# A change to a kernel

A Trainium2 kernel in Tile for eight cores. Each change is traced through the code before it is run; then its result is given, and at the end why.

## The reference

~~~python
import numpy as np
import jax
import jax.numpy as jnp
def _softmax(x, axis=-1):
    return jax.nn.softmax(x, axis=axis)
def _gelu(x):
    return jax.nn.gelu(x, approximate=True)
def _silu(x):
    return jax.nn.silu(x)
def _sigmoid(x):
    return jax.nn.sigmoid(x)
def _layernorm(x, axis=-1, eps=1e-05):
    m = jnp.mean(x, axis=axis, keepdims=True)
    v = jnp.var(x, axis=axis, keepdims=True)
    return (x - m) / jnp.sqrt(v + eps)
def _scatter_add(tgt, idx, src, axis=0):
    return tgt.at[idx].add(src)
def _segment_sum(src, seg, n):
    return jax.ops.segment_sum(src, seg, n)
kernel_name = 'mk_macaron_d1_jaxref_r8_10ee32'
def setup_float32(seed: int=0):
    np.random.seed(seed)
    _w = jnp.asarray
    def _L0_attn_setup():
        import jax, jax.numpy as jnp
        import numpy as np
        HEADS = 16
        DIM_HEAD = 64
        B, T, C = (4, 256, 128)
        def apply_rope(x):
            d = x.shape[-1]
            seq_len = x.shape[1]
            inv_freq = 1.0 / 10000.0 ** (jnp.arange(0, d, 2, dtype=jnp.float32) / d)
            pos = jnp.arange(seq_len, dtype=jnp.float32)
            ang = pos[:, None] * inv_freq[None, :]
            sin = jnp.sin(ang)[None]
            cos = jnp.cos(ang)[None]
            x1, x2 = (x[..., 0::2], x[..., 1::2])
            rot = jnp.stack([x1 * cos - x2 * sin, x1 * sin + x2 * cos], axis=-1)
            return rot.reshape(x.shape)
        key = jax.random.key(0)
        ks = jax.random.split(key, 6)
        inner = HEADS * DIM_HEAD
        w = 0.02
        return {'x': jax.random.normal(ks[0], (B, T, C), dtype=jnp.float32), 'Wq': jax.random.normal(ks[1], (C, inner), dtype=jnp.float32) * w, 'Wk': jax.random.normal(ks[2], (C, inner), dtype=jnp.float32) * w, 'Wv': jax.random.normal(ks[3], (C, inner), dtype=jnp.float32) * w, 'Wo': jax.random.normal(ks[4], (inner, C), dtype=jnp.float32) * w, 'bo': jnp.zeros((C,), dtype=jnp.float32)}
    _L0_attn_in = _L0_attn_setup()
    def _L0_ffn_setup():
        import jax, jax.numpy as jnp
        import numpy as np
        B, S, D = (4, 256, 128)
        E, F = (8, 512)
        key = jax.random.key(0)
        ks = jax.random.split(key, 5)
        x = jax.random.normal(ks[0], (B, S, D), dtype=jnp.float32)
        switch_w = jax.random.normal(ks[1], (D, E), dtype=jnp.float32) * D ** (-0.5)
        switch_b = jnp.zeros((E,), dtype=jnp.float32)
        w1 = jax.random.normal(ks[2], (E, D, F), dtype=jnp.float32) * D ** (-0.5)
        b1 = jnp.zeros((E, F), dtype=jnp.float32)
        w2 = jax.random.normal(ks[3], (E, F, D), dtype=jnp.float32) * F ** (-0.5)
        b2 = jnp.zeros((E, D), dtype=jnp.float32)
        return {'x': x, 'switch_w': switch_w, 'switch_b': switch_b, 'w1': w1, 'b1': b1, 'w2': w2, 'b2': b2}
    _L0_ffn_in = _L0_ffn_setup()
    _d = {'L0_attn_x': _L0_attn_in['x'], 'L0_attn_Wq': _L0_attn_in['Wq'], 'L0_attn_Wk': _L0_attn_in['Wk'], 'L0_attn_Wv': _L0_attn_in['Wv'], 'L0_attn_Wo': _L0_attn_in['Wo'], 'L0_attn_bo': _L0_attn_in['bo'], 'L0_ffn_switch_w': _L0_ffn_in['switch_w'], 'L0_ffn_switch_b': _L0_ffn_in['switch_b'], 'L0_ffn_w1': _L0_ffn_in['w1'], 'L0_ffn_b1': _L0_ffn_in['b1'], 'L0_ffn_w2': _L0_ffn_in['w2'], 'L0_ffn_b2': _L0_ffn_in['b2']}
    _x0 = _d['L0_attn_x']
    _d['L0_attn_x'] = jax.random.normal(jax.random.fold_in(jax.random.key(0), 1), (8, 512, 128), dtype=_x0.dtype)
    del _x0
    return _d
def reference_float32(L0_attn_x, L0_attn_Wq, L0_attn_Wk, L0_attn_Wv, L0_attn_Wo, L0_attn_bo, L0_ffn_switch_w, L0_ffn_switch_b, L0_ffn_w1, L0_ffn_b1, L0_ffn_w2, L0_ffn_b2):
    def _L0_attn_ref(x, Wq, Wk, Wv, Wo, bo):
        import jax, jax.numpy as jnp
        import numpy as np
        HEADS = 16
        DIM_HEAD = 64
        B, T, C = (4, 256, 128)
        def apply_rope(x):
            d = x.shape[-1]
            seq_len = x.shape[1]
            inv_freq = 1.0 / 10000.0 ** (jnp.arange(0, d, 2, dtype=jnp.float32) / d)
            pos = jnp.arange(seq_len, dtype=jnp.float32)
            ang = pos[:, None] * inv_freq[None, :]
            sin = jnp.sin(ang)[None]
            cos = jnp.cos(ang)[None]
            x1, x2 = (x[..., 0::2], x[..., 1::2])
            rot = jnp.stack([x1 * cos - x2 * sin, x1 * sin + x2 * cos], axis=-1)
            return rot.reshape(x.shape)
        b, t, c = x.shape
        h, d = (HEADS, DIM_HEAD)
        scale = d ** (-0.5)
        def split_heads(z):
            return z.reshape(b, t, h, d).transpose(0, 2, 1, 3).reshape(b * h, t, d)
        q = split_heads(x @ Wq)
        k = split_heads(x @ Wk)
        v = split_heads(x @ Wv)
        q = apply_rope(q)
        k = apply_rope(k)
        sim = jnp.einsum('bid,bjd->bij', q, k) * scale
        causal = jnp.tril(jnp.ones((t, t), dtype=bool))
        sim = jnp.where(causal[None], sim, -jnp.inf)
        attn = jax.nn.softmax(sim, axis=-1)
        out = jnp.einsum('bij,bjd->bid', attn, v)
        out = out.reshape(b, h, t, d).transpose(0, 2, 1, 3).reshape(b, t, h * d)
        return out @ Wo + bo
    def _L0_ffn_ref(x, switch_w, switch_b, w1, b1, w2, b2):
        import jax, jax.numpy as jnp
        import numpy as np
        B, S, D = (4, 256, 128)
        E, F = (8, 512)
        b, s, d = x.shape
        t = x.reshape(-1, d)
        logits = t @ switch_w + switch_b
        route_prob = jax.nn.softmax(logits, axis=-1)
        route_prob_max = jnp.max(route_prob, axis=-1)
        routes = jnp.argmax(route_prob, axis=-1)
        out = jnp.zeros_like(t)
        n_experts = w1.shape[0]
        for e in range(n_experts):
            h = jax.nn.gelu(t @ w1[e] + b1[e])
            y = h @ w2[e] + b2[e]
            mask = (routes == e)[:, None]
            out = jnp.where(mask, y, out)
        out = out * route_prob_max[:, None]
        return out.reshape(b, s, d)
    x = L0_attn_x
    x = x + 0.5 * _L0_ffn_ref(_layernorm(x, axis=-1), L0_ffn_switch_w, L0_ffn_switch_b, L0_ffn_w1, L0_ffn_b1, L0_ffn_w2, L0_ffn_b2)
    x = x + _L0_attn_ref(_layernorm(x, axis=-1), L0_attn_Wq, L0_attn_Wk, L0_attn_Wv, L0_attn_Wo, L0_attn_bo)
    x = x + 0.5 * _L0_ffn_ref(_layernorm(x, axis=-1), L0_ffn_switch_w, L0_ffn_switch_b, L0_ffn_w1, L0_ffn_b1, L0_ffn_w2, L0_ffn_b2)
    return x
_drawn_inputs = setup_float32
def setup_float32(seed=0):
    import zlib
    import numpy as np
    out = dict(_drawn_inputs(seed))
    spreads = {'L0_attn_bo': (0.0, 0.1),
     'L0_ffn_switch_b': (0.0, 0.1),
     'L0_ffn_b1': (0.0, 0.297),
     'L0_ffn_b2': (0.0, 0.1)}
    factors = {'L0_attn_Wq': 8.0, 'L0_attn_Wk': 8.0, 'L0_attn_Wv': 3.143, 'L0_attn_Wo': 2.935}
    for name, (base, spread) in spreads.items():
        noise = np.random.default_rng([zlib.crc32(name.encode()), seed]).standard_normal(out[name].shape)
        drawn = base * np.exp(spread * noise) if base else spread * noise
        out[name] = jnp.asarray(drawn.astype(out[name].dtype))
    for name, factor in factors.items():
        out[name] = (out[name] * factor).astype(out[name].dtype)
    return out
def setup_inputs():
    return {k: jnp.asarray(v).astype(jnp.bfloat16) for k, v in setup_float32(0).items()}
def reference(**inputs):
    out = reference_float32(**{k: v.astype(jnp.float32) for k, v in inputs.items()})
    return jax.tree.map(lambda v: v.astype(jnp.bfloat16), out)
~~~

## The kernel

This version passes the check below. Parts that the changes do not touch are left out, as marked.

~~~python
import numpy as np
import ml_dtypes
import concourse.bass as bass
import concourse.tile as tile
from concourse import mybir
from concourse.libnrt import get_dma_mask_from_physical, logical_to_physical_core_id, CoreAddress
BF = mybir.dt.bfloat16
F32 = mybir.dt.float32
ALU = mybir.AluOpType
ACTF = mybir.ActivationFunctionType
AX = mybir.AxisListType
ENG = mybir.EngineType
def input_shard_spec():
    return {"L0_attn_x": (("core_a", "core_b", "hbm"), None, None)}
def _consts():
    bf = ml_dtypes.bfloat16
    f = 1.0 / 10000.0 ** (np.arange(0, 64, 2, dtype=np.float64) / 64)
    ang = np.arange(512)[None, :] * f[:, None]
    C = np.tile(np.cos(ang), (4, 1))
    S = np.tile(np.sin(ang), (4, 1))
    rope = np.stack([C, S], 1).astype(bf)
    return rope
def kernel(tc, ins, outs):
# ... lines 24 to 27 left out
    with (
        tc.sbuf_pool(name="const", bufs=1) as cp,
        tc.sbuf_pool(name="work", bufs=1) as wp,
        tc.sbuf_pool(name="dbl", bufs=2) as dp,
        tc.sbuf_pool(name="xep", bufs=6) as xp,
        tc.psum_pool(name="pbig", bufs=2) as pb,
        tc.psum_pool(name="pffn", bufs=2) as pf,
        tc.psum_pool(name="psml", bufs=2) as ps,
    ):
        xin = cp.tile([128, 4, 128], BF, name="xin")
# ... lines 38 to 40 left out
        sw = cp.tile([128, 8], BF, name="sw")
        nc.sync.dma_start(out=sw[:], in_=ins["L0_ffn_switch_w"][:, :])
        small = cp.tile([128, 16], BF, name="small")
        nc.vector.memset(small[:], 0.0)
        nc.scalar.dma_start(out=small[0:1, 0:8], in_=ins["L0_ffn_switch_b"][:].rearrange("(o e) -> o e", o=1))
        idt = cp.tile([128, 128], BF, name="idt")
        nc.vector.memset(idt[:], 1.0)
        nc.gpsimd.affine_select(idt[:], idt[:], pattern=[[1, 128]], compare_op=ALU.is_equal, fill=0.0, base=0, channel_multiplier=-1)
        ident = idt[:]
        selt = cp.tile([128, 128], BF, name="selt")
# ... lines 51 to 53 left out
        w8t = cp.tile([128, 8], F32, name="w8t")
        nc.gpsimd.iota(w8t[:], pattern=[[-1, 8]], base=8, channel_multiplier=0, allow_small_or_imprecise_dtypes=True)
        w8 = w8t[:]
        w8pt = cp.tile([128, 1], F32, name="w8pt")
        nc.gpsimd.iota(w8pt[:], pattern=[[0, 1]], base=8, channel_multiplier=-1, allow_small_or_imprecise_dtypes=True)
        w8p = w8pt[:]
        warm = cp.tile([128, 1], F32, name="warm")
        nc.vector.memset(warm[:], 0.0)
        nc.scalar.activation(warm[:], warm[:], ACTF.Gelu_apprx_tanh)
        w1 = cp.tile([128, 8, 512], BF, name="w1")
# ... lines 64 to 66 left out
        b1 = cp.tile([128, 512], BF, name="b1")
        b2 = cp.tile([128, 128], BF, name="b2")
# ... lines 69 to 72 left out
        w2 = cp.tile([128, 8, 4, 128], BF, name="w2")
        w2v = ins["L0_ffn_w2"].rearrange("e (p k) d -> p e k d", k=4)
        for q in range(2):
            nc.sync.dma_start(out=w2[:, 4 * q:4 * q + 4], in_=w2v[:, 4 * q:4 * q + 4])
        wqk = cp.tile([128, 2, 1024], BF, name="wqk")
        nc.sync.dma_start(out=wqk[:, 0, :], in_=ins["L0_attn_Wq"][:, :])
        nc.sync.dma_start(out=wqk[:, 1, :], in_=ins["L0_attn_Wk"][:, :])
        rope = cp.tile([128, 2, 512], BF, name="rope")
        nc.sync.dma_start(out=rope[:], in_=rope_d[:, :, :])
        wv = cp.tile([128, 1024], BF, name="wv")
        nc.sync.dma_start(out=wv[:], in_=ins["L0_attn_Wv"][:, :])
        wo = cp.tile([128, 8, 128], BF, name="wo")
        nc.sync.dma_start(out=wo[:], in_=ins["L0_attn_Wo"].rearrange("(k p) d -> p k d", p=128))
        bo = cp.tile([128, 128], BF, name="bo")
        nc.sync.dma_start(out=bo[:], in_=ins["L0_attn_bo"][:].rearrange("(o d) -> o d", o=1).broadcast_to([128, 128]))
        b2h = cp.tile([128, 128], BF, name="b2h")
        nc.gpsimd.tensor_scalar(b2h[:], b2[:], 0.5, None, op0=ALU.mult)
        F16 = mybir.dt.float16
        CAP = 128
        upt = cp.tile([128, 128], BF, name="upt")
        nc.vector.memset(upt[:], 1.0)
        nc.gpsimd.affine_select(upt[:], upt[:], pattern=[[1, 128]], compare_op=ALU.is_ge, fill=0.0, base=-1, channel_multiplier=-1)
        ones = cp.tile([128, 128], BF, name="ones")
        nc.vector.memset(ones[:], 1.0)
        iota = cp.tile([128, 8 * CAP], F16, name="iota")
        nc.gpsimd.iota(iota[:], pattern=[[1, 8 * CAP]], base=1, channel_multiplier=0, allow_small_or_imprecise_dtypes=True)
        base1 = cp.tile([128, 4, 8], F32, name="base1")
        nc.gpsimd.iota(base1[:], pattern=[[0, 4], [CAP, 8]], base=1, channel_multiplier=0, allow_small_or_imprecise_dtypes=True)
        slcol = cp.tile([128, 8], F32, name="slcol")
        nc.gpsimd.iota(slcol[:], pattern=[[CAP, 8]], base=1, channel_multiplier=1, allow_small_or_imprecise_dtypes=True)
        id16 = cp.tile([128, 128], F16, name="id16")
        nc.gpsimd.tensor_copy(id16[:], ident)
        ehot = cp.tile([128, 8 * CAP], BF, name="ehot")
        nc.gpsimd.memset(ehot[:], 1.0)
        nc.gpsimd.affine_select(ehot[:], ehot[:], pattern=[[1, 8 * CAP]], compare_op=ALU.is_ge, fill=0.0, base=0, channel_multiplier=-CAP)
        nc.gpsimd.affine_select(ehot[:], ehot[:], pattern=[[-1, 8 * CAP]], compare_op=ALU.is_ge, fill=0.0, base=CAP - 1, channel_multiplier=CAP)
        recv = cp.tile([128, 8, 4, 128], BF, name="recv")
        vx = [cp.tile([128, 16, 65], BF, name=f"vx{i}") for i in range(4)]
        for i in range(4):
            nc.gpsimd.memset(vx[i][:, :, 64:65], 1.0)
        nc.gpsimd.memset(recv[:], 0.0)
        I32 = mybir.dt.int32
        def run(g):
            for _ in g:
                pass
        def layernorm(x, key, tag="s", xn=None):
            n = len(x)
            st = wp.tile([128, n, 6], F32, name=f"st{key}")
            mv = wp.tile([128, n, 2], F32, name=f"mv{key}")
            rs = wp.tile([128, n], F32, name=f"rs{key}")
            if xn is None:
                xn = wp.tile([128, n, 128], BF, name=f"xn{key}")
# ... lines 125 to 127 left out
            vv = wp.tile([128, n], F32, name=f"vv{key}")
            nv = wp.tile([128, n], F32, name=f"nv{key}")
            tt = wp.tile([128, n], F32, name=f"tt{key}")
# ... lines 131 to 140 left out
            tp = ps.tile([128, n, 128], BF, name=f"tp{key}", tag=tag)
            for i in range(n):
                nc.tensor.transpose(tp[:, i, :], xn[:, i, :], ident)
            xnT = wp.tile([128, n, 128], BF, name=f"xnT{key}")
            nc.vector.tensor_copy(xnT[:], tp[:])
            return xnT
        def moe_tiles(key):
            return {"xn": wp.tile([128, 4, 128], BF, name=f"mxn{key}", tag="mxn"), "m": wp.tile([128, 4, 8], BF, name=f"mm{key}", tag="mm"),
                    "gh": wp.tile([128, 4], F32, name=f"mgh{key}", tag="mgh"), "key": key}
        def route(x, lo, mt):
# ... lines 151 to 154 left out
            lg = ps.tile([128, n, 8], F32, name=f"lg{key}", tag="s")
# ... lines 156 to 158 left out
            mx = wp.tile([128, n, 1], F32, name=f"mx{key}")
            nc.vector.tensor_reduce(mx[:].rearrange("p n o -> p (n o)"), lg[:], axis=AX.X, op=ALU.max)
            mxb = mx[:].broadcast_to([128, n, 8])
            v = wp.tile([128, n, 8], F32, name=f"v{key}")
            nc.vector.tensor_tensor(v[:], lg[:], mxb, op=ALU.is_equal)
            nc.vector.tensor_tensor(v[:], v[:], w8t[:].rearrange("p (o e) -> p o e", o=1).broadcast_to([128, n, 8]), op=ALU.mult)
            vm = wp.tile([128, n, 1], F32, name=f"vm{key}")
            nc.vector.tensor_reduce(vm[:].rearrange("p n o -> p (n o)"), v[:], axis=AX.X, op=ALU.max)
            nc.vector.tensor_tensor(mt["m"][:, lo:lo + n], v[:], vm[:].broadcast_to([128, n, 8]), op=ALU.is_equal)
            z = wp.tile([128, n, 8], F32, name=f"z{key}")
            nc.vector.tensor_tensor(z[:], lg[:], mxb, op=ALU.subtract)
            yield
            th = wp.tile([128, n, 8], F32, name=f"th{key}")
            nc.scalar.activation(th[:], z[:], ACTF.Tanh, scale=0.5)
            def gate():
                td = wp.tile([128, n, 8], F32, name=f"td{key}")
                nc.vector.tensor_scalar(td[:], th[:], -1.0, 1.0, op0=ALU.mult, op1=ALU.add)
                nc.vector.reciprocal(td[:], td[:])
                nc.vector.scalar_tensor_tensor(td[:], th[:], 1.0, td[:], op0=ALU.add, op1=ALU.mult)
                sm = wp.tile([128, n], F32, name=f"sm{key}")
                nc.vector.tensor_reduce(sm[:], td[:], axis=AX.X, op=ALU.add)
                nc.vector.reciprocal(sm[:], sm[:])
                nc.vector.tensor_scalar(mt["gh"][:, lo:lo + n], sm[:], 0.5, None, op0=ALU.mult)
            mt[f"gate{lo}"] = gate
            yield
        oks = cp.tile([128, 2], F32, name="oks")
        def moe(x, xo, mt, idx):
            key = mt["key"]
            m = mt["m"]
            cum = ps.tile([128, 4, 8], F32, name=f"cum{key}", tag="s")
            nc.tensor.matmul(cum[:], lhsT=upt[:], rhs=m[:], start=True, stop=False, skip_group_check=True)
            for j in range(3):
                nc.tensor.matmul(cum[:, j + 1:4], lhsT=ones[:], rhs=m[:, j:j + 1].broadcast_to([128, 3 - j, 8]), start=False, stop=(j == 2), skip_group_check=True)
            a = wp.tile([128, 4, 8], F32, name=f"ca{key}")
            nc.vector.scalar_tensor_tensor(a[:], cum[:], float(CAP), m[:], op0=ALU.is_lt, op1=ALU.mult)
            b = wp.tile([128, 4, 8], F32, name=f"cb{key}")
            nc.vector.tensor_tensor(b[:], cum[:], base1[:], op=ALU.add)
            nc.vector.tensor_tensor(b[:], b[:], a[:], op=ALU.mult)
            sl = wp.tile([128, 4], F32, name=f"sl{key}")
            nc.vector.tensor_reduce(sl[:], b[:], axis=AX.X, op=ALU.add)
            pm = [wp.tile([128, 8 * CAP], BF, name=f"pm{key}{i}", tag=f"pm{i}") for i in range(4)]
            for i in range(4):
                nc.vector.tensor_scalar(pm[i][:], iota[:], sl[:, i:i + 1], None, op0=ALU.is_equal)
            xp_ = pb.tile([128, 2, 512], F32, name=f"xd{key}", tag="b")
            for i in range(4):
                for half in range(2):
                    nc.tensor.matmul(xp_[:, half, :], lhsT=mt["xn"][:, i, :], rhs=pm[i][:, 512 * half:512 * half + 512], start=(i == 0), stop=(i == 3))
            xe = wp.tile([128, 2, 512], BF, name=f"mxe{key}", tag="mxe")
            nc.scalar.copy(xe[:, 0], xp_[:, 0])
            nc.vector.tensor_copy(xe[:, 1], xp_[:, 1])
            xef = xe[:].rearrange("p a s -> p (a s)")
            yield
            slh = wp.tile([128, 4], F16, name=f"slh{key}")
            nc.vector.tensor_copy(slh[:], sl[:])
            sb_ = ps.tile([128, 4, 128], F32, name=f"slb{key}", tag="s")
            for i in range(4):
                nc.tensor.matmul(sb_[:, i, :], lhsT=slh[:, i:i + 1].broadcast_to([128, 128]), rhs=id16[:], start=True, stop=True)
            slb = wp.tile([128, 512], F16, name=f"slbs{key}", tag="slbs")
            nc.vector.tensor_copy(slb[:], sb_[:].rearrange("p i t -> p (i t)"))
            nc.vector.tensor_reduce(oks[:, idx:idx + 1], a[:].rearrange("p i e -> p (i e)"), axis=AX.X, op=ALU.add)
            pt = [wp.tile([128, 512], BF, name=f"pt_{key}{e}", tag=f"pT{e}") for e in range(8)]
            hss = [wp.tile([128, 4, 256], BF, name=f"mhs{key}{q}", tag=f"mhs{q}") for q in range(4)]
            for q in range(4):
                hb = pb.tile([128, 4, 256], F32, name=f"mh{key}{q}", tag="b")
                for u in range(2):
                    e = 2 * q + u
                    for k in range(4):
                        nc.tensor.matmul(hb[:, k, 128 * u:128 * u + 128], lhsT=w1[:, e, k::4], rhs=xef[:, CAP * e:CAP * e + CAP],
                                         start=(u == 0 and k % 2 == 0), stop=False, skip_group_check=True)
                for k in range(4):
                    nc.tensor.matmul(hb[:, k, :], lhsT=b1[:, k::4], rhs=ehot[:, 256 * q:256 * q + 256], start=False, stop=True, skip_group_check=True)
                nc.scalar.activation(hss[q][:], hb[:], ACTF.Gelu_apprx_tanh)
                for u in range(2):
                    e = 2 * q + u
                    nc.vector.tensor_scalar(pt[e][:], slb[:], slcol[:, e:e + 1], None, op0=ALU.is_equal)
            yield
            for g in [k for k in mt if k.startswith("gate")]:
                mt[g]()
            comb = ps.tile([128, 4, 128], F32, name=f"comb{key}", tag="s")
            ys = [wp.tile([128, 2, 128], BF, name=f"mys{key}{q}", tag=f"mys{q}") for q in range(4)]
            def back(q):
                for u in range(2):
                    e = 2 * q + u
                    for i in range(4):
                        nc.tensor.matmul(comb[:, i, :], lhsT=pt[e][:, 128 * i:128 * i + 128], rhs=ys[q][:, u, :],
                                         start=(e == 0 and i == 0), stop=(e == 7), skip_group_check=True)
            for q in range(4):
                y = pf.tile([128, 2, 128], F32, name=f"my{key}{q}", tag="f")
                for u in range(2):
                    e = 2 * q + u
                    for k in range(4):
                        nc.tensor.matmul(y[:, u, :], lhsT=hss[q][:, k, 128 * u:128 * u + 128], rhs=w2[:, e, k, :], start=(k == 0), stop=False)
                    nc.tensor.matmul(y[:, u, :], lhsT=ehot[:, CAP * e:CAP * e + CAP], rhs=b2[:], start=False, stop=True)
                nc.vector.tensor_copy(ys[q][:], y[:])
                if q:
                    back(q - 1)
            back(3)
            for i in range(4):
                nc.vector.scalar_tensor_tensor(xo[i], comb[:, i, :], mt["gh"][:, i:i + 1], x[i], op0=ALU.mult, op1=ALU.add)
            yield
        def ffn(x, xo, key, solo, st=None):
            st = {} if st is None else st
            xnT = layernorm(x, key)
            xnTf = xnT[:].rearrange("p i t -> p (i t)")
            yield
            lg = ps.tile([128, 2, 8], F32, name=f"lg{key}", tag="s")
            for i in range(2):
                nc.tensor.matmul(lg[:, i, :], lhsT=xnT[:, i, :], rhs=sw[:], start=True, stop=False)
                nc.tensor.matmul(lg[:, i, :], lhsT=row0, rhs=small[:, 0:8], start=False, stop=True)
            mx = wp.tile([128, 2], F32, name=f"mx{key}")
            nc.vector.tensor_reduce(mx[:], lg[:], axis=AX.X, op=ALU.max)
            v = wp.tile([128, 2, 8], F32, name=f"v{key}")
            for i in range(2):
                nc.vector.scalar_tensor_tensor(v[:, i, :], lg[:, i, :], mx[:, i:i + 1], w8, op0=ALU.is_equal, op1=ALU.mult)
            vm = wp.tile([128, 2], BF, name=f"vm{key}")
            nc.vector.tensor_reduce(vm[:], v[:], axis=AX.X, op=ALU.max)
            eb = ps.tile([128, 2, 128], F32, name=f"eb{key}", tag="s")
            for i in range(2):
                nc.tensor.matmul(eb[:, i, :], lhsT=vm[:, i:i + 1].broadcast_to([128, 128]), rhs=ident, start=True, stop=True)
            ebs = wp.tile([128, 256], BF, name=f"ebs{key}")
            nc.vector.tensor_copy(ebs[:], eb[:].rearrange("p i t -> p (i t)"))
            mT = wp.tile([128, 256], BF, name=f"mT{key}")
            nmx = wp.tile([128, 2], F32, name=f"nmx{key}")
            nc.vector.tensor_scalar(nmx[:], mx[:], -0.5, None, op0=ALU.mult)
            th = wp.tile([128, 2, 8], F32, name=f"th{key}")
            for i in range(2):
                nc.scalar.activation(th[:, i, :], lg[:, i, :], ACTF.Tanh, bias=nmx[:, i:i + 1], scale=0.5)
            td = wp.tile([128, 2, 8], F32, name=f"td{key}")
            nc.vector.tensor_scalar(td[:], th[:], -1.0, 1.0, op0=ALU.mult, op1=ALU.add)
            nc.vector.reciprocal(td[:], td[:])
            nc.vector.scalar_tensor_tensor(td[:], th[:], 1.0, td[:], op0=ALU.add, op1=ALU.mult)
            sm = wp.tile([128, 2], F32, name=f"sm{key}")
            nc.vector.tensor_reduce(sm[:], td[:], axis=AX.X, op=ALU.add)
            yield
            if solo:
                hb = pb.tile([128, 4, 256], F32, name=f"h{key}", tag="b")
                hh = [hb[:, 2 * u:2 * u + 2] for u in range(2)]
            else:
                hh = [pf.tile([128, 2, 256], F32, name=f"h{key}{u}", tag="f")[:] for u in range(2)]
            for ep in range(4):
                for u in range(2):
                    e = 2 * ep + u
                    xe = xp.tile([128, 256], BF, name=f"xe{key}{e}", tag="xe")
                    nc.vector.scalar_tensor_tensor(xe[:], ebs[:], float(8 - e), xnTf, op0=ALU.is_equal, op1=ALU.mult)
                    for k in range(4):
                        nc.tensor.matmul(hh[k // 2][:, k % 2, :], lhsT=w1[:, e, k::4], rhs=xe[:], start=(e == 0 and k % 2 == 0), stop=False, skip_group_check=True)
                yield
            nc.vector.tensor_scalar(mT[:], ebs[:], w8p, None, op0=ALU.is_equal)
            mTf = mT[:]
            for k in range(4):
                nc.tensor.matmul(hh[k // 2][:, k % 2, :], lhsT=b1[:, k::4], rhs=mTf, start=False, stop=True, skip_group_check=True)
            if not st:
                st["hs"] = wp.tile([128, 4, 256], BF, name=f"hs{key}")
                st["gm"] = wp.tile([128, 2, 8], F32, name=f"gm{key}")
                st["acc"] = wp.tile([128, 2, 128], F32, name=f"acc{key}")
            hs, gm, acc = st["hs"], st["gm"], st["acc"]
            for u in range(2):
                nc.scalar.activation(hs[:, 2 * u:2 * u + 2, :], hh[u], ACTF.Gelu_apprx_tanh)
            gt = wp.tile([128, 2], F32, name=f"gt{key}")
            nc.vector.reciprocal(gt[:], sm[:])
            gh = wp.tile([128, 2], F32, name=f"gh{key}")
            nc.vector.tensor_scalar(gh[:], gt[:], 0.5, None, op0=ALU.mult)
            vmf = wp.tile([128, 2], F32, name=f"vmf{key}")
            nc.vector.tensor_copy(vmf[:], vm[:])
            for i in range(2):
                nc.vector.tensor_scalar(gm[:, i, :], v[:, i, :], vmf[:, i:i + 1], gh[:, i:i + 1], op0=ALU.is_equal, op1=ALU.mult)
            bsel = ps.tile([128, 2, 128], F32, name=f"bs{key}", tag="s")
            for i in range(2):
                nc.tensor.matmul(bsel[:, i, :], lhsT=mT[:, 128 * i:128 * i + 128], rhs=b2h[:], start=True, stop=True)
            for i in range(2):
                nc.vector.scalar_tensor_tensor(acc[:, i, :], bsel[:, i, :], gt[:, i:i + 1], x[i], op0=ALU.mult, op1=ALU.add)
            yield
            for i in range(2):
                for half in range(2):
                    if solo and (key == "f0" or i == 1):
                        y = pb.tile([128, 2, 4, 128], F32, name=f"y{key}{i}{half}", tag="b")[:, 0]
                    else:
                        y = pf.tile([128, 4, 128], F32, name=f"y{key}{i}{half}", tag="f")[:]
                    for k in range(4):
                        nc.tensor.matmul(y, lhsT=hs[:, k, 128 * i:128 * i + 128],
                                         rhs=w2[:, 4 * half:4 * half + 4, k, :], start=(k == 0), stop=(k == 3))
                    for e in range(4 * half, 4 * half + 4):
                        dst = xo[i] if e == 7 else acc[:, i, :]
                        nc.vector.scalar_tensor_tensor(dst, y[:, e % 4, :], gm[:, i, e:e + 1], acc[:, i, :], op0=ALU.mult, op1=ALU.add)
                    yield
        rks = {}
        xbs = [cp.tile([128, 2, 128], F32, name=f"xb{h}") for h in range(2)]
        rct = cp.tile([128, 4, 16], F32, name="rct")
        def attn(x, xo, hf, slow=False):
            if slow:
                for _ in ():
                    yield
            aT = layernorm(x, f"a{hf}{int(slow)}", "s")
            aTf = aT[:].rearrange("p i t -> p (i t)")
            xb = xbs[hf]
            for i in range(2):
                nc.gpsimd.tensor_tensor(xb[:, i, :], x[i], bo[:], op=ALU.add)
            at = [] if slow else [wp.tile([128, 1024], BF, name=f"at{hf}{i}") for i in range(2)]
            def proj(g):
                pq = pb.tile([128, 2, 2, 256], F32, name=f"pq{hf}{g}{int(slow)}", tag="b")
                for z in range(2):
                    for par in range(2):
                        nc.tensor.matmul(pq[:, z, par, :], lhsT=wqk[:, z, 256 * g + par:256 * g + 256:2], rhs=aTf, start=True, stop=True)
                qs = dp.tile([128, 4, 256], BF, name=f"qs{hf}{g}{int(slow)}", tag="qs")
                nc.scalar.copy(qs[:], pq[:].rearrange("p z a t -> p (z a) t"))
                t1 = dp.tile([128, 2, 2, 256], BF, name=f"t1{hf}{g}{int(slow)}", tag="t1")
                t2 = dp.tile([128, 2, 2, 256], BF, name=f"t2{hf}{g}{int(slow)}", tag="t2")
                Cb = rope[:, 0:1, 256 * hf:256 * hf + 256].broadcast_to([128, 4, 256])
                Sb = rope[:, 1:2, 256 * hf:256 * hf + 256].broadcast_to([128, 4, 256])
                nc.vector.tensor_tensor(t1[:].rearrange("p z a t -> p (z a) t"), qs[:], Cb, op=ALU.mult)
                nc.vector.tensor_tensor(t2[:].rearrange("p z a t -> p (z a) t"), qs[:], Sb, op=ALU.mult)
                r = wp.tile([128, 2, 2, 256], BF, name=f"r{hf}{g}{int(slow)}", tag=f"r{hf}{g}")
                nc.vector.tensor_tensor(r[:, :, 0, :], t1[:, :, 0, :], t2[:, :, 1, :], op=ALU.subtract)
                (nc.gpsimd if g >= 2 else nc.vector).tensor_tensor(r[:, :, 1, :], t2[:, :, 0, :], t1[:, :, 1, :], op=ALU.add)
                rks[hf, g] = r
            def vproj(i):
                pv = pb.tile([128, 16, 64], F32, name=f"pv{hf}{i}{int(slow)}", tag="b")
                for half in range(2):
                    nc.tensor.matmul(pv[:, 8 * half:8 * half + 8, :], lhsT=aT[:, i, :], rhs=wv[:, 512 * half:512 * half + 512], start=True, stop=True)
                nc.scalar.copy(vx[2 * hf + i][:, :, 0:64], pv[:])
            def scores(g):
# ... lines 380 to 385 left out
                for bi, bank in enumerate(banks):
                    w = sum(b[2] for b in bank)
                    scs = [pb.tile([128, 2, 512], F32, name=f"sc{hf}{g}{pr}{bi}", tag="b") for pr in range(2)]
# ... lines 389 to 396 left out
                    for pr in range(2):
                        pt = dp.tile([128, 2, w], BF, name=f"pt{hf}{g}{pr}{bi}", tag=f"pt{pr}{bi}")
# ... lines 399 to 404 left out
            def pvout(g, loc):
                for i in range(2):
                    it = 2 * hf + i
                    o = ps.tile([128, 4, 65], F32, name=f"o{hf}{g}{i}", tag="s")
                    for hh in range(4):
                        for j in range(it + 1):
                            pt, e = loc[hh // 2, j]
                            c0 = e - 256 + 128 * i
                            nc.tensor.matmul(o[:, hh, :], lhsT=pt[:, hh % 2, c0:c0 + 128], rhs=vx[j][:, 4 * g + hh, :],
                                             start=(j == 0), stop=(j == it))
                    rc = rct[:, it, 4 * g:4 * g + 4]
                    nc.vector.reciprocal(rc, o[:, :, 64])
                    nc.vector.tensor_tensor(at[i][:, 256 * g:256 * g + 256].rearrange("p (h d) -> p h d", h=4), o[:, :, 0:64],
                                            rc.rearrange("p (h o) -> p h o", o=1).broadcast_to([128, 4, 64]), op=ALU.mult)
# ... lines 419 to 427 left out
            yield
            prev = None
            for g in range(4):
                loc = scores(g)
# ... lines 432 to 436 left out
                if g + 2 < 4:
                    proj(g + 2)
                    yield
                if prev is not None:
                    pvout(g - 1, prev)
                    yield
# ... lines 443 to 445 left out
            fin = [wout(at[i][:], xb[:, i, :], xo[i], f"{hf}{i}") for i in range(2)]
            for f in fin:
                next(f)
            yield
            for f in fin:
                run(f)
            yield
        def wout(a, xbi, dst, key):
            aTs = dp.tile([128, 8, 128], BF, name=f"aTs{key}", tag="aTs")
            tp = ps.tile([128, 8, 128], BF, name=f"otp{key}", tag="s")
            for k in range(8):
                nc.tensor.transpose(tp[:, k, :], a[:, 128 * k:128 * k + 128], ident)
            nc.scalar.copy(aTs[:], tp[:])
            yield
            op = ps.tile([128, 128], F32, name=f"op{key}", tag="s")
            for k in range(8):
                nc.tensor.matmul(op[:], lhsT=aTs[:, k, :], rhs=wo[:, k, :], start=(k == 0), stop=(k == 7))
            nc.vector.tensor_tensor(dst, op[:], xbi, op=ALU.add)
        flag = cp.tile([1, 1], I32, name="flag")
        def guard():
            rv = rct[:].rearrange("p a b -> p (a b)")
            cl = wp.tile([128, 64], F32, name="g_cl")
            nc.vector.tensor_scalar(cl[:], rv, 1e-25, 1e25, op0=ALU.max, op1=ALU.min)
            nc.vector.tensor_tensor(cl[:], cl[:], rv, op=ALU.is_equal)
            rd = wp.tile([128, 1], F32, name="g_rd")
            nc.vector.tensor_reduce(rd[:], cl[:], axis=AX.X, op=ALU.add)
            for k in range(2):
                nc.vector.tensor_tensor(rd[:], rd[:], oks[:, k:k + 1], op=ALU.add)
            rb = wp.tile([128, 1], BF, name="g_rb")
            nc.vector.tensor_copy(rb[:], rd[:])
            fp = ps.tile([1, 1], F32, name="g_fp", tag="s")
            nc.tensor.matmul(fp[:], lhsT=rb[:], rhs=vx[0][:, 0, 64:65], start=True, stop=True)
            nc.vector.tensor_copy(flag[:], fp[:])
        def slow_attn():
            atl = wp.tile([128, 4, 1024], BF, name="atl")
            mng = wp.tile([128, 4, 512], BF, name="mng")
            nc.gpsimd.memset(mng[:], 0.0)
            nc.gpsimd.affine_select(mng[:], mng[:], pattern=[[128, 4], [-1, 512]], compare_op=ALU.is_ge, fill=-1e30, base=0, channel_multiplier=1)
            for g in range(4):
                kst = wp.tile([128, 2, 2, 512], BF, name=f"kst{g}", tag="kst")
                for h in range(2):
                    nc.vector.tensor_copy(kst[:, :, :, 256 * h:256 * h + 256], rks[h, g][:])
                vst = wp.tile([128, 4, 4, 65], BF, name=f"vst{g}", tag="vst")
                for j in range(4):
                    nc.vector.tensor_copy(vst[:, j], vx[j][:, 4 * g:4 * g + 4, :])
                with tc.For_i(0, 4, 1) as i:
                    qst = wp.tile([128, 2, 128], BF, name=f"qst{g}", tag="qst")
                    nc.vector.tensor_copy(qst[:], kst[:, 0, :, bass.ds(i * 128, 128)])
                    atst = wp.tile([128, 4, 64], BF, name=f"atst{g}", tag="atst")
                    for hd in range(4):
                        hp = 32 * hd
                        sc = ps.tile([128, 512], F32, name=f"sl_sc{g}{hd}", tag="s")
                        for par in range(2):
                            nc.tensor.matmul(sc[:], lhsT=qst[hp:hp + 32, par, :], rhs=kst[hp:hp + 32, 1, par, :], start=(par == 0), stop=(par == 1), tile_position=(hp, 0))
                        ms = wp.tile([128, 512], F32, name=f"sl_ms{g}{hd}", tag="sl_ms")
                        nc.vector.tensor_tensor(ms[:], sc[:], mng[:, bass.ds(i, 1), :].rearrange("p o t -> p (o t)"), op=ALU.add)
                        nm = wp.tile([128, 1], F32, name=f"sl_nm{g}{hd}", tag="sl_nm")
                        nc.vector.tensor_reduce(nm[:], ms[:], axis=AX.X, op=ALU.max)
                        nc.vector.tensor_scalar(nm[:], nm[:], -0.125, None, op0=ALU.mult)
                        pp = wp.tile([128, 512], BF, name=f"sl_pp{g}{hd}", tag="sl_pp")
                        dn = wp.tile([128, 1], F32, name=f"sl_dn{g}{hd}", tag="sl_dn")
                        nc.scalar.activation(pp[:], ms[:], ACTF.Exp, bias=nm[:], scale=0.125, accum_out=dn[:])
                        nc.vector.reciprocal(dn[:], dn[:])
                        tp = ps.tile([128, 4, 128], BF, name=f"sl_tp{g}{hd}", tag="s")
                        for j in range(4):
                            nc.tensor.transpose(tp[:, j, :], pp[:, 128 * j:128 * j + 128], ident)
                        pT = wp.tile([128, 4, 128], BF, name=f"sl_pT{g}{hd}", tag="sl_pT")
                        nc.vector.tensor_copy(pT[:], tp[:])
                        o = ps.tile([128, 64], F32, name=f"sl_o{g}{hd}", tag="s")
                        for j in range(4):
                            nc.tensor.matmul(o[:], lhsT=pT[:, j, :], rhs=vst[:, j, hd, 0:64], start=(j == 0), stop=(j == 3))
                        nc.vector.tensor_scalar(atst[:, hd, :], o[:], dn[:], None, op0=ALU.mult)
                    nc.vector.tensor_copy(atl[:, bass.ds(i, 1), 256 * g:256 * g + 256].rearrange("p o d -> p (o d)"), atst[:].rearrange("p h d -> p (h d)"))
            x2l = wp.tile([128, 4, 128], F32, name="x2l")
            xbl = wp.tile([128, 4, 128], F32, name="xbl")
            for h in range(2):
                nc.gpsimd.tensor_copy(xbl[:, 2 * h:2 * h + 2], xbs[h][:])
            with tc.For_i(0, 4, 1) as i:
                sat = wp.tile([128, 1024], BF, name="sl_at")
                nc.vector.tensor_copy(sat[:], atl[:, bass.ds(i, 1)].rearrange("p o d -> p (o d)"))
                sxb = wp.tile([128, 128], F32, name="sl_xb")
                nc.vector.tensor_copy(sxb[:], xbl[:, bass.ds(i, 1)].rearrange("p o d -> p (o d)"))
                sx = wp.tile([128, 128], F32, name="sl_x2")
                run(wout(sat[:], sxb[:], sx[:], "sl"))
                nc.vector.tensor_copy(x2l[:, bass.ds(i, 1)].rearrange("p o d -> p (o d)"), sx[:])
            return x2l
        def slow():
            def dense(src, dst):
                with tc.For_i(0, 2, 1) as h:
                    sx = wp.tile([128, 2, 128], F32, name="sl_sx" + dst.name, tag="sl_sx")
                    nc.vector.tensor_copy(sx[:], src[:, bass.ds(h * 2, 2)])
                    sy = wp.tile([128, 2, 128], F32, name="sl_sy" + dst.name, tag="sl_sy")
                    run(ffn([sx[:, i, :] for i in range(2)], [sy[:, i, :] for i in range(2)], "sl" + dst.name, True))
                    nc.vector.tensor_copy(dst[:, bass.ds(h * 2, 2)], sy[:])
            x1l = wp.tile([128, 4, 128], F32, name="x1l")
            dense(xin, x1l)
            for h in range(2):
                run(attn([x1l[:, 2 * h + i, :] for i in range(2)], None, h, True))
            x2l = slow_attn()
            yl = wp.tile([128, 4, 128], F32, name="yl")
            dense(x2l, yl)
            for h in range(2):
                nc.vector.tensor_copy(parts[h][:], yl[:, 2 * h:2 * h + 2])
        x0 = [xin[:, i, :] for i in range(4)]
        x1 = [cp.tile([128, 128], F32, name=f"x1{i}")[:] for i in range(4)]
        x2 = [cp.tile([128, 128], F32, name=f"x2{i}")[:] for i in range(4)]
        parts = [cp.tile([128, 2, 128], BF, name=f"mine{h}") for h in range(2)]
        mine = [parts[i // 2][:, i % 2, :] for i in range(4)]
        def weave(gens, order):
            for c in order:
                next(gens[c], None)
        def steps(g, n):
            for _ in range(n):
                next(g)
        with tc.collective(replica_groups=[list(range(8))], shared_outs=[recv[:]], sems=2) as cc:
            mf = moe_tiles("f")
            run(route(x0, 0, mf))
# ... lines 563 to 602 left out
~~~

## The check

Each version is built for the chip and then run in the instruction-level simulator with its race detector on. The run must end, and the outputs must be finite and agree with the reference within bounds. A version can fail by a data race, a semaphore race, a deadlock, NaN or inf, wrong values, a read of memory that it has not written, or a refusal by the build. The simulator fills memory that was never written with NaN and refuses most reads of bytes that still belong to an earlier tile. Tile gives a tile its slot at its first write; tiles of one tag take their slots in the order in which the code first writes them, while other ready work may be reordered; a deadlock over slots is found when the kernel is built.

## Change 1, to the kernel above

~~~diff
--- before.py
+++ after.py
@@ -29,9 +29,8 @@
         tc.sbuf_pool(name="const", bufs=1) as cp,
         tc.sbuf_pool(name="work", bufs=1) as wp,
         tc.sbuf_pool(name="dbl", bufs=2) as dp,
-        tc.sbuf_pool(name="xep", bufs=6) as xp,
-        tc.psum_pool(name="pbig", bufs=2) as pb,
-        tc.psum_pool(name="pffn", bufs=2) as pf,
+        tc.sbuf_pool(name="xep", bufs=3) as xp,
+        tc.psum_pool(name="pbig", bufs=3) as pb,
         tc.psum_pool(name="psml", bufs=2) as ps,
     ):
         xin = cp.tile([128, 4, 128], BF, name="xin")
@@ -88,7 +87,8 @@
         b2h = cp.tile([128, 128], BF, name="b2h")
         nc.gpsimd.tensor_scalar(b2h[:], b2[:], 0.5, None, op0=ALU.mult)
         F16 = mybir.dt.float16
-        CAP = 128
+        CAP = 192
+        NB = 8 * CAP // 128
         upt = cp.tile([128, 128], BF, name="upt")
         nc.vector.memset(upt[:], 1.0)
         nc.gpsimd.affine_select(upt[:], upt[:], pattern=[[1, 128]], compare_op=ALU.is_ge, fill=0.0, base=-1, channel_multiplier=-1)
@@ -98,8 +98,8 @@
         nc.gpsimd.iota(iota[:], pattern=[[1, 8 * CAP]], base=1, channel_multiplier=0, allow_small_or_imprecise_dtypes=True)
         base1 = cp.tile([128, 4, 8], F32, name="base1")
         nc.gpsimd.iota(base1[:], pattern=[[0, 4], [CAP, 8]], base=1, channel_multiplier=0, allow_small_or_imprecise_dtypes=True)
-        slcol = cp.tile([128, 8], F32, name="slcol")
-        nc.gpsimd.iota(slcol[:], pattern=[[CAP, 8]], base=1, channel_multiplier=1, allow_small_or_imprecise_dtypes=True)
+        slcol = cp.tile([128, NB], F32, name="slcol")
+        nc.gpsimd.iota(slcol[:], pattern=[[128, NB]], base=1, channel_multiplier=1, allow_small_or_imprecise_dtypes=True)
         id16 = cp.tile([128, 128], F16, name="id16")
         nc.gpsimd.tensor_copy(id16[:], ident)
         ehot = cp.tile([128, 8 * CAP], BF, name="ehot")
@@ -199,13 +199,14 @@
             pm = [wp.tile([128, 8 * CAP], BF, name=f"pm{key}{i}", tag=f"pm{i}") for i in range(4)]
             for i in range(4):
                 nc.vector.tensor_scalar(pm[i][:], iota[:], sl[:, i:i + 1], None, op0=ALU.is_equal)
-            xp_ = pb.tile([128, 2, 512], F32, name=f"xd{key}", tag="b")
+            xd = [pb.tile([128, 2, 512], F32, name=f"xd{key}{z}", tag="b") for z in range(2)]
             for i in range(4):
-                for half in range(2):
-                    nc.tensor.matmul(xp_[:, half, :], lhsT=mt["xn"][:, i, :], rhs=pm[i][:, 512 * half:512 * half + 512], start=(i == 0), stop=(i == 3))
-            xe = wp.tile([128, 2, 512], BF, name=f"mxe{key}", tag="mxe")
-            nc.scalar.copy(xe[:, 0], xp_[:, 0])
-            nc.vector.tensor_copy(xe[:, 1], xp_[:, 1])
+                for c in range(3):
+                    nc.tensor.matmul(xd[c // 2][:, c % 2, :], lhsT=mt["xn"][:, i, :], rhs=pm[i][:, 512 * c:512 * c + 512], start=(i == 0), stop=(i == 3))
+            xe = wp.tile([128, 3, 512], BF, name=f"mxe{key}", tag="mxe")
+            nc.scalar.copy(xe[:, 0], xd[0][:, 0])
+            nc.vector.tensor_copy(xe[:, 1], xd[0][:, 1])
+            nc.scalar.copy(xe[:, 2], xd[1][:, 0])
             xef = xe[:].rearrange("p a s -> p (a s)")
             yield
             slh = wp.tile([128, 4], F16, name=f"slh{key}")
@@ -216,39 +217,37 @@
             slb = wp.tile([128, 512], F16, name=f"slbs{key}", tag="slbs")
             nc.vector.tensor_copy(slb[:], sb_[:].rearrange("p i t -> p (i t)"))
             nc.vector.tensor_reduce(oks[:, idx:idx + 1], a[:].rearrange("p i e -> p (i e)"), axis=AX.X, op=ALU.add)
-            pt = [wp.tile([128, 512], BF, name=f"pt_{key}{e}", tag=f"pT{e}") for e in range(8)]
-            hss = [wp.tile([128, 4, 256], BF, name=f"mhs{key}{q}", tag=f"mhs{q}") for q in range(4)]
-            for q in range(4):
-                hb = pb.tile([128, 4, 256], F32, name=f"mh{key}{q}", tag="b")
-                for u in range(2):
-                    e = 2 * q + u
-                    for k in range(4):
-                        nc.tensor.matmul(hb[:, k, 128 * u:128 * u + 128], lhsT=w1[:, e, k::4], rhs=xef[:, CAP * e:CAP * e + CAP],
-                                         start=(u == 0 and k % 2 == 0), stop=False, skip_group_check=True)
+            pt = [wp.tile([128, 512], BF, name=f"pt_{key}{z}", tag=f"pT{z}") for z in range(NB)]
+            hss = [wp.tile([128, 4, CAP], BF, name=f"mhs{key}{e}", tag=f"mhs{e}") for e in range(8)]
+            nb = 0
+            for e in range(8):
+                hb = pb.tile([128, 4, 256], F32, name=f"mh{key}{e}", tag="b")
                 for k in range(4):
-                    nc.tensor.matmul(hb[:, k, :], lhsT=b1[:, k::4], rhs=ehot[:, 256 * q:256 * q + 256], start=False, stop=True, skip_group_check=True)
-                nc.scalar.activation(hss[q][:], hb[:], ACTF.Gelu_apprx_tanh)
-                for u in range(2):
-                    e = 2 * q + u
-                    nc.vector.tensor_scalar(pt[e][:], slb[:], slcol[:, e:e + 1], None, op0=ALU.is_equal)
+                    nc.tensor.matmul(hb[:, k, 0:CAP], lhsT=w1[:, e, k::4], rhs=xef[:, CAP * e:CAP * e + CAP], start=True, stop=False)
+                    nc.tensor.matmul(hb[:, k, 0:CAP], lhsT=b1[:, k::4], rhs=ehot[:, CAP * e:CAP * e + CAP], start=False, stop=True)
+                nc.scalar.activation(hss[e][:], hb[:, :, 0:CAP], ACTF.Gelu_apprx_tanh)
+                while nb < NB * (e + 1) // 8:
+                    nc.vector.tensor_scalar(pt[nb][:], slb[:], slcol[:, nb:nb + 1], None, op0=ALU.is_equal)
+                    nb += 1
             yield
             for g in [k for k in mt if k.startswith("gate")]:
                 mt[g]()
             comb = ps.tile([128, 4, 128], F32, name=f"comb{key}", tag="s")
-            ys = [wp.tile([128, 2, 128], BF, name=f"mys{key}{q}", tag=f"mys{q}") for q in range(4)]
+            ys = [wp.tile([128, 3, 128], BF, name=f"mys{key}{q}", tag=f"mys{q}") for q in range(4)]
             def back(q):
-                for u in range(2):
-                    e = 2 * q + u
+                for z in range(3 * q, 3 * q + 3):
                     for i in range(4):
-                        nc.tensor.matmul(comb[:, i, :], lhsT=pt[e][:, 128 * i:128 * i + 128], rhs=ys[q][:, u, :],
-                                         start=(e == 0 and i == 0), stop=(e == 7), skip_group_check=True)
+                        nc.tensor.matmul(comb[:, i, :], lhsT=pt[z][:, 128 * i:128 * i + 128], rhs=ys[q][:, z % 3, :],
+                                         start=(z == 0 and i == 0), stop=(z == NB - 1), skip_group_check=True)
             for q in range(4):
-                y = pf.tile([128, 2, 128], F32, name=f"my{key}{q}", tag="f")
-                for u in range(2):
+                y = pb.tile([128, 3, 128], F32, name=f"my{key}{q}", tag="b")
+                for (z, p0, p1, u, s0) in ((0, 0, 128, 0, 0), (1, 0, 64, 0, 128), (1, 64, 128, 1, 0), (2, 0, 128, 1, 64)):
                     e = 2 * q + u
                     for k in range(4):
-                        nc.tensor.matmul(y[:, u, :], lhsT=hss[q][:, k, 128 * u:128 * u + 128], rhs=w2[:, e, k, :], start=(k == 0), stop=False)
-                    nc.tensor.matmul(y[:, u, :], lhsT=ehot[:, CAP * e:CAP * e + CAP], rhs=b2[:], start=False, stop=True)
+                        nc.tensor.matmul(y[p0:p1, z, :], lhsT=hss[e][:, k, s0:s0 + p1 - p0], rhs=w2[:, e, k, :], start=(k == 0), stop=False,
+                                         tile_position=(0, p0), skip_group_check=True)
+                for z in range(3):
+                    nc.tensor.matmul(y[:, z, :], lhsT=ehot[:, 384 * q + 128 * z:384 * q + 128 * z + 128], rhs=b2[:], start=False, stop=True, skip_group_check=True)
                 nc.vector.tensor_copy(ys[q][:], y[:])
                 if q:
                     back(q - 1)
@@ -294,7 +293,7 @@
                 hb = pb.tile([128, 4, 256], F32, name=f"h{key}", tag="b")
                 hh = [hb[:, 2 * u:2 * u + 2] for u in range(2)]
             else:
-                hh = [pf.tile([128, 2, 256], F32, name=f"h{key}{u}", tag="f")[:] for u in range(2)]
+                raise NotImplementedError
             for ep in range(4):
                 for u in range(2):
                     e = 2 * ep + u
@@ -308,9 +307,9 @@
             for k in range(4):
                 nc.tensor.matmul(hh[k // 2][:, k % 2, :], lhsT=b1[:, k::4], rhs=mTf, start=False, stop=True, skip_group_check=True)
             if not st:
-                st["hs"] = wp.tile([128, 4, 256], BF, name=f"hs{key}")
+                st["hs"] = wp.tile([128, 4, 256], BF, name=f"hs{key}", tag="d_hs")
                 st["gm"] = wp.tile([128, 2, 8], F32, name=f"gm{key}")
-                st["acc"] = wp.tile([128, 2, 128], F32, name=f"acc{key}")
+                st["acc"] = wp.tile([128, 2, 128], F32, name=f"acc{key}", tag="d_acc")
             hs, gm, acc = st["hs"], st["gm"], st["acc"]
             for u in range(2):
                 nc.scalar.activation(hs[:, 2 * u:2 * u + 2, :], hh[u], ACTF.Gelu_apprx_tanh)
@@ -330,10 +329,7 @@
             yield
             for i in range(2):
                 for half in range(2):
-                    if solo and (key == "f0" or i == 1):
-                        y = pb.tile([128, 2, 4, 128], F32, name=f"y{key}{i}{half}", tag="b")[:, 0]
-                    else:
-                        y = pf.tile([128, 4, 128], F32, name=f"y{key}{i}{half}", tag="f")[:]
+                    y = pb.tile([128, 2, 4, 128], F32, name=f"y{key}{i}{half}", tag="b")[:, 0]
                     for k in range(4):
                         nc.tensor.matmul(y, lhsT=hs[:, k, 128 * i:128 * i + 128],
                                          rhs=w2[:, 4 * half:4 * half + 4, k, :], start=(k == 0), stop=(k == 3))
@@ -343,6 +339,7 @@
                     yield
         rks = {}
         xbs = [cp.tile([128, 2, 128], F32, name=f"xb{h}") for h in range(2)]
+        atl = cp.tile([128, 4, 1024], BF, name="atl")
         rct = cp.tile([128, 4, 16], F32, name="rct")
         def attn(x, xo, hf, slow=False):
             if slow:
@@ -353,7 +350,7 @@
             xb = xbs[hf]
             for i in range(2):
                 nc.gpsimd.tensor_tensor(xb[:, i, :], x[i], bo[:], op=ALU.add)
-            at = [] if slow else [wp.tile([128, 1024], BF, name=f"at{hf}{i}") for i in range(2)]
+            at = [atl[:, 2 * hf + i, :] for i in range(2)]
             def proj(g):
                 pq = pb.tile([128, 2, 2, 256], F32, name=f"pq{hf}{g}{int(slow)}", tag="b")
                 for z in range(2):
@@ -443,7 +440,7 @@
                 prev = loc
             pvout(3, prev)
             yield
-            fin = [wout(at[i][:], xb[:, i, :], xo[i], f"{hf}{i}") for i in range(2)]
+            fin = [wout(at[i], xb[:, i, :], xo[i], f"{hf}{i}") for i in range(2)]
             for f in fin:
                 next(f)
             yield
@@ -477,7 +474,6 @@
             nc.tensor.matmul(fp[:], lhsT=rb[:], rhs=vx[0][:, 0, 64:65], start=True, stop=True)
             nc.vector.tensor_copy(flag[:], fp[:])
         def slow_attn():
-            atl = wp.tile([128, 4, 1024], BF, name="atl")
             mng = wp.tile([128, 4, 512], BF, name="mng")
             nc.gpsimd.memset(mng[:], 0.0)
             nc.gpsimd.affine_select(mng[:], mng[:], pattern=[[128, 4], [-1, 512]], compare_op=ALU.is_ge, fill=-1e30, base=0, channel_multiplier=1)
@@ -537,12 +533,12 @@
                     sy = wp.tile([128, 2, 128], F32, name="sl_sy" + dst.name, tag="sl_sy")
                     run(ffn([sx[:, i, :] for i in range(2)], [sy[:, i, :] for i in range(2)], "sl" + dst.name, True))
                     nc.vector.tensor_copy(dst[:, bass.ds(h * 2, 2)], sy[:])
-            x1l = wp.tile([128, 4, 128], F32, name="x1l")
+            x1l = wp.tile([128, 4, 128], F32, name="x1l", tag="xl")
             dense(xin, x1l)
             for h in range(2):
                 run(attn([x1l[:, 2 * h + i, :] for i in range(2)], None, h, True))
             x2l = slow_attn()
-            yl = wp.tile([128, 4, 128], F32, name="yl")
+            yl = wp.tile([128, 4, 128], F32, name="yl", tag="xl")
             dense(x2l, yl)
             for h in range(2):
                 nc.vector.tensor_copy(parts[h][:], yl[:, 2 * h:2 * h + 2])
~~~

### Trace

1. Hunks in order.
 - Pools: `xep` 6 to 3 buffers, `pbig` 2 to 3, `pffn` removed.
 - Constants: `CAP` 128 to 192, `NB` = 1536 // 128 = 12. `iota` and `ehot` become 1536 wide, and `base1` steps by 192.
 - `slcol`: 12 columns with step 128.
 - Dispatch: two `xd` tiles of tag "b", three 512-column chunks, `xe` [128, 3, 512].
 - Hidden layer: one `hb` per expert, eight `hss` tiles of [128, 4, 192], twelve `pt` tiles.
 - Output: `ys` [128, 3, 128], `back` over 12 blocks, `y` in `pb` with partition-split matmuls, and the bias matmuls moved to a second loop.
 - `ffn`: the non-solo arm raises, tags `d_hs` and `d_acc` are added, and `y` is always in `pb`.
 - `atl`: moved to `cp`, and `at` becomes slices of it.
 - `wout(at[i], ...)`, and `x1l`/`yl` share tag "xl".

2. PSUM space. Tag "b" has its largest tile at 2 x 512 x 4 = 4096 bytes, which is two banks; three buffers make 6 banks. Tag "s" has at most 2048 bytes in the printed code, so two buffers make 2 banks. The total is 8 of 8.

3. SBUF space.
 - Growth in bytes per partition: `pm` 4 x 1024 = 4096, `iota` 1024, `ehot` 1024, `xe` 1024, `pt` 4 x 1024 = 4096, `hss` 8 x 1536 - 4 x 2048 = 4096, `ys` 4 x 256 = 1024. That is 16384, a few bytes for `slcol` aside.
 - Savings: the four `at` tiles 8192 (`atl` existed already), `xep` 3 x 512 = 1536, `xl` 2048, `d_hs` 2048, `d_acc` 1024. That is 14848.
 - Net growth is about 1.5 KiB. The full total cannot be formed because lines are left out, so the sum is not pursued.

4. Slot numbers. Is 1536 exact in `iota`'s F16? fp16 holds integers exactly to 2048, and `slh` carries the same range, so yes. `sl` is `cum + base1` masked by `a`, that is 1 + 192e + rank with rank < 192, hence at most 1536. A dropped token gives 0, which matches no column.

5. Dispatch. For c = 0, 1, 2 the target is `xd[0][:, 0]`, `xd[0][:, 1]`, `xd[1][:, 0]`, each one bank of its own. The loop over i is outside, so three groups are open at once, but in three banks; `start=(i == 0)` of one cannot clear another. `xd[1][:, 1]` is never written, and the copies read only `xd[0][:, 0]`, `xd[0][:, 1]` and `xd[1][:, 0]`. All of `xe` is written before `xef` is read.

6. Hidden layer. In `hb`, k = 0 and 1 share bank 0 at columns 0 and 256; k = 2 and 3 share bank 1. For k = 0 the w1 matmul starts and the b1 matmul stops. Only then does k = 1 start and clear the bank's bits, when k = 0 needs no further addition. The Trainium skill's PSUM page says `first_mm` clears bits and not data, so k = 0 stays intact. The activation reads `hb[:, :, 0:CAP]`, all of it written.

7. `pt` loop: `NB * (e + 1) // 8` gives 1, 3, 4, 6, 7, 9, 10, 12 for e = 0..7. All twelve are written, with `slcol` indices 0..11, before `back` runs. Block z covers slots 128z + 1 + p, which agrees with `ys[q][:, z % 3]` for z = 3q..3q + 2.

8. Geometry of `y`, q = 0. Slots 0..383 belong to experts 0 and 1.
 - (0, 0, 128, 0, 0): expert 0, slots 0..127.
 - (1, 0, 64, 0, 128): expert 0, slots 128..191 on partitions 0..63.
 - (1, 64, 128, 1, 0): expert 1, slots 0..63 on partitions 64..127.
 - (2, 0, 128, 1, 64): expert 1, slots 64..191.

 The widths of `hss[e][:, k, s0:s0 + p1 - p0]` are 128, 64, 64, 128, matching the outputs. `tile_position=(0, p0)` matches the output's start partition, 0 or 64. Every row tile is 0, so no two row tiles meet in the bank. The indices are right.

9. Written bits of `y`. The tile is 3 x 128 x 4 = 1536 bytes, so all three z lie in one 2 KiB bank. Question: do the starts of later groups disturb earlier groups that still wait for their bias?
 - z = 0: k = 0 starts, clears quadrants 0..3 and sets bits on columns 0..127; k = 1..3 add. The data is the full product, with the group still open (`stop=False`).
 - z = 1, partitions 0..63: `start=(k == 0)` clears the whole bank in quadrants 0 and 1, columns 0..127 of z = 0 included. Its own bits on columns 128..255 are then set.
 - z = 1, partitions 64..127: the same in quadrants 2 and 3. No z = 0 bit is left.
 - z = 2: `start` at k = 0 clears all four quadrants, so z = 1's bits go too. Only columns 256..383 are set.
 - Then `for z in range(3):` runs `nc.tensor.matmul(y[:, z, :], lhsT=ehot[...], rhs=b2[:], start=False, stop=True, ...)`. For z = 0 the bits are clear, so the matmul overwrites: the block becomes b2 alone. For z = 1 likewise. For z = 2 the bits are set, and b2 is added properly.

 The PSUM page states exactly this: the next matmul without `first_mm` after such a clear overwrites the partial sum, with no error raised. The code before the change placed the bias matmul inside the u loop, before the next start, so it was safe there. These matmuls write one bank of one tile, so Tile keeps them in traced order on the queue, and TensorE matmuls complete in queue order, so this sequence holds on every schedule. `skip_group_check=True` is passed on these matmuls.

10. Does the fault reach the output? `ys[q]` holds b2 only in blocks 0 and 1 of every q. With 512 tokens over 8 experts the mean is 64 per expert. An even expert's first 128 slots lie in z = 0 and an odd expert's first 64 in z = 1, so most tokens get only the bias in place of the expert's output. That output is of order one and is scaled by 0.5 times the gate, a large error. The values stay finite.

11. Can the fallback hide it? `guard` uses `rct` and `oks`; `oks` counts accepted tokens from `a` and never looks at `y`. A core with overflow would take the slow route, but a larger CAP makes overflow rarer. The lines that use `flag` are left out.

12. Remaining places.
 - `raise NotImplementedError`: the printed caller of `ffn` passes `True`; other callers, if any, are among left-out lines, as is any remaining use of `pf`.
 - Tag "xl": `x1l` is last read in the slow `attn` calls, before `dense(x2l, yl)` first writes `yl`.
 - Tag "b": the printed tiles hold at most two slots together (`xd`, `scs`), with three present, so no cycle shows.
 - `at[i]` is already an access pattern, and `wout` and `pvout` only slice it.

13. Weighing. The one certain fault is step 9: deferred bias matmuls overwrite two of every three blocks in both MoE layers. It is silent, orders nothing wrongly and reads no unwritten bytes. A build refusal through SBUF space or hidden names is only possible. The forecast is a run that ends with finite but wrong outputs.

Verdict before the run: it gives wrong values (chance of passing: 4 in 100).

### Result

The version gave wrong values.

~~~text
AssertionError: relative error 2.734226e-01 > 2e-2
assert 0.2734226128433526 < 0.02
~~~

## Trying a fix

Step 9 found this fault: the relative error of 2.734226e-01 against 2e-2 fits blocks z = 0 and z = 1 of `y` holding only `b2`. A repair can add each block's bias before the next block's `start` clears the shared bank's bits.

~~~diff
--- before.py
+++ after.py
@@ -247,6 +247,6 @@
                         nc.tensor.matmul(y[p0:p1, z, :], lhsT=hss[e][:, k, s0:s0 + p1 - p0], rhs=w2[:, e, k, :], start=(k == 0), stop=False,
                                          tile_position=(0, p0), skip_group_check=True)
-                for z in range(3):
-                    nc.tensor.matmul(y[:, z, :], lhsT=ehot[:, 384 * q + 128 * z:384 * q + 128 * z + 128], rhs=b2[:], start=False, stop=True, skip_group_check=True)
+                    if p1 == 128:
+                        nc.tensor.matmul(y[:, z, :], lhsT=ehot[:, 384 * q + 128 * z:384 * q + 128 * z + 128], rhs=b2[:], start=False, stop=True, skip_group_check=True)
                 nc.vector.tensor_copy(ys[q][:], y[:])
                 if q:
~~~

`p1 == 128` holds once per block, after all its parts, so each bias is added while the block's bits are set in all four quadrants. The two halves of z = 1 clear different quadrants. Later starts clear bits but leave finished data. Matmul counts and space stay equal. The remaining risk is a second numerical fault hidden by the first or one in left-out lines; the printed slot arithmetic shows none. Chance of passing: 91 in 100.

The patched version passed the check.

The pass confirms that the `y` groups were the only fault the check could see; the patched version was not run on a chip. The patch cures the fault: each bias closes its block before the next block's first start. It keeps CAP at 192, the shared bank and the partition split, moves only the place of the bias matmuls, and adds none. The printed code shows no other place to mend.

## Why change 1 failed

The rule comes from the Trainium skill's PSUM page: a first matmul clears bits, not data, over the whole bank in the quadrants it writes, and a later matmul without the flag overwrites where the bit is clear. Before the change each bias matmul closed its group before the next start in the bank. The page measured this rule on trn2, so a chip would be wrong too (not run).

The trace in hindsight. The forecast before the run was right, and for the real cause: steps 9 and 10 hold and decide the case. Recounted: eight PSUM banks, about 16384 bytes of growth against 14848 saved, the `pt` counts 1, 3, 4, 6, 7, 9, 10, 12, and the four pieces of `y`. Step 10's "order one" was an estimate. Steps 11 and 12 left the use of `flag`, other callers of `ffn` and uses of `pf` to left-out lines. The run reached the comparison, so space, names and the slots of tag "b" did not stop the build; the patched version passes with the geometry of step 8 unchanged.

To carry over. When a change moves part of an accumulation group, such as its closing matmul, past the starts of other groups, list the groups left open in each PSUM bank and quadrant, and check that no later start in the same bank and quadrant comes before the last accumulation of an earlier one. A start in another quadrant of the bank does no harm.
